# A change to a kernel

A Trainium2 kernel in raw Bass. Each change is traced through the code before it is run; then its result is given, and at the end why.

## The inputs

From the reference program:

~~~python
kernel_name = 'mk_xattn_ffn_d1_seqx_r4_355d5a'
~~~

The reference program's inputs, by name, type and shape:

~~~text
x: float32 [32, 128, 256]
ctx_1024: float32 [32, 128, 256]
L0_xattn_Wq: float32 [256, 256]
L0_xattn_bq: float32 [256]
L0_xattn_Wk: float32 [256, 256]
L0_xattn_bk: float32 [256]
L0_xattn_Wv: float32 [256, 256]
L0_xattn_bv: float32 [256]
L0_xattn_Wo: float32 [256, 256]
L0_xattn_bo: float32 [256]
L0_xattn_alpha: float32 [1, 16, 1, 1]
L0_ffn_Wr: float32 [256, 8]
L0_ffn_W1: float32 [8, 256, 1024]
L0_ffn_b1: float32 [8, 1024]
L0_ffn_W2: float32 [8, 1024, 256]
L0_ffn_b2: float32 [8, 256]
~~~

## The kernel

This version passes the check below. Parts that the changes do not touch are left out, as marked.

~~~python
import itertools
from contextlib import ExitStack
import numpy as np
import concourse.bass as bass
from concourse import mybir
F32, BF16, F16, I32 = mybir.dt.float32, mybir.dt.bfloat16, mybir.dt.float16, mybir.dt.int32
ALU, ACT, AX = mybir.AluOpType, mybir.ActivationFunctionType, mybir.AxisListType
P = 128
NB, D, NH, DK = 32, 256, 16, 16
NP = NB // 2
T = NB * P
DC = D // P
NE, H = 8, 1024
HC = H // P
EPS = 1e-5
TWO = 1
SLOT = TWO * P
NSLOT = 2 * T // SLOT + NE - 1
SOON = 20
SOON_PAIR = 11
REGION = T + SLOT
REC = D + NE + 1
NSPLIT = 3
STRIP = 32
# ... lines 25 to 28 left out
ONE = 1 << 23
LN2 = float(np.log(2.0))
# ... lines 31 to 61 left out
def build(nc, ctx, io):
    (x, c, wq, bq, wk, bk, wv, bv, wo, bo, alpha, wr, w1, b1, w2, b2, out) = io
    sems = {}
    def sig(event):
        name = PLACE[event][0] if event in PLACE else event
        if name not in sems:
            sems[name] = ctx.enter_context(nc.semaphore(name))
        return sems[name]
    def at(event, count):
        _, i, m = PLACE.get(event, ("", 0, 1))
        return sig(event), (count - 1) * m + i + 1
    def dma(event, count):
        return sig(event), 16 * count
# ... lines 75 to 82 left out
    xrec_d = nc.dram_tensor("xrec", [NE * REGION + SLOT, REC], I32).ap()
    w2s_d = nc.dram_tensor("w2s", [NE, P, 2 * HC * D], F16).ap()
    def alloc(stack, name, shape, dt):
        return stack.enter_context(nc.sbuf_tensor(name, shape, dt))
    def bank(name, shape, dt):
        return ctx.enter_context(nc.psum_tensor(name, shape, dt))
    w1s = alloc(ctx, "w1s", [P, NE, 2, DC, H], F16)
    id16 = alloc(ctx, "id16", [P, P], F16)
    ones_f = alloc(ctx, "ones_f", [P, P], F32)
    k1 = alloc(ctx, "k1", [P, NE], I32)
    k2 = alloc(ctx, "k2", [P, NE], I32)
    kb = alloc(ctx, "kb", [P, NE], I32)
# ... lines 95 to 103 left out
    slot_n = alloc(ctx, "slot_n", [1, NSLOT, NE], I32)
    past = alloc(ctx, "past", [1, NSLOT, NE], F32)
    n_past = alloc(ctx, "n_past", [1, NSLOT], F32)
    start = alloc(ctx, "start", [1, NSLOT], F32)
    rowf = alloc(ctx, "rowf", [1, NSLOT], F32)
    slot_e = alloc(ctx, "slot_e", [1, NSLOT], I32)
    slot_row = alloc(ctx, "slot_row", [1, NSLOT], I32)
    mk = alloc(ctx, "mk", [P, NE], I32)
    hsc = alloc(ctx, "hsc", [P, NE], I32)
# ... lines 113 to 118 stand in the diff
    gen = [bank(f"gen{i}", [P, 512], F32) for i in range(3)]
    def turn(what, p):
        return gen[bank_of[place[what, p]]]
    def bank_free(bank, end):
        i = max(i for i in range(end) if bank_of[i] == bank)
        return at(turns[i][2], turns[i][3])
    def pe_turn(pe, what, p):
        i = place[what, p]
# ... lines 127 to 129 left out
    wo_sb = alloc(ctx, "wo_sb", [P, DC, D], F32)
    wr_sb = alloc(ctx, "wr_sb", [P, DC, NE], F32)
# ... lines 132 to 138 left out
    mhalf = alloc(ctx, "mhalf", [P, 1], F32)
# ... lines 140 to 144 left out
    ot = alloc(ctx, "ot", [P, DC, P], F32)
    xres, x1, xn2 = [[alloc(ctx, f"{name}{b}", [P, D], F32) for b in range(2)] for name in ("xres", "x1", "xn2")]
    xn2t = alloc(ctx, "xn2t", [P, DC, P], F32)
# ... lines 148 to 155 left out
    b1ss = alloc(ctx, "b1ss", [P, NE], F32)
# ... lines 157 to 161 left out
    with ExitStack() as a:
        pair = lambda stack, name, shape, dt: [alloc(stack, f"{name}{b}", shape, dt) for b in range(2)]
        wq_sb = alloc(a, "wq_sb", [P, DC, D], F32)
        wk_sb = alloc(a, "wk_sb", [P, DC, D], F32)
        wv_sb = alloc(a, "wv_sb", [P, DC, D], F32)
# ... lines 167 to 169 left out
        bv_sb = alloc(a, "bv_sb", [P, DC], F32)
# ... lines 171 to 182 left out
        cin = pair(a, "cin", [P, 2, DC, P], F32)
        xct = pair(a, "xct", [P, DC, P], F32)
# ... lines 185 to 192 left out
        na = {k: alloc(a, f"na_{k}", [P, 2, 2 * NH], I32 if k in ("mant", "ex") else F32)
              for k in ("mant", "ex", "exf", "ln", "ah", "y", "y2", "n2y2", "rn", "coef", "r1", "r2")}
# ... lines 195 to 213 left out
        def weight_tile(which, ex, part):
            if which == 1:
                return w1s[:, ex:ex + 1, part, :, :].rearrange("p o k h -> p (o k h)")
# ... lines 217 to 219 left out
        def expert_of(eng, s):
            if s == 0:
                eng.wait_ge(*at("soon", 1))
            if s == SOON:
                eng.wait_ge(*at("tables", 1))
            return eng.value_load(slot_e[0:1, s:s + 1], min_val=0, max_val=NE - 1)
        def sync_program(sp):
            def load(b, p):
                row = (2 * p + b) * P
                if p:
                    sp.wait_ge(*at(f"xn{b}", p))
                sp.dma_start(xin[b][:, :], x[row:row + P, :]).then_inc(sig(f"ldx{b}"), 16)
                if p >= 2:
                    sp.wait_ge(*at(f"v{b}", p - 1))
                sp.dma_start(cin[b][:, p % 2, :, :].rearrange("q k t -> q (k t)"), c[row:row + P, :]).then_inc(sig(f"ldc{b}_{p % 2}"), 16)
            def residual(b, p):
                if p:
                    sp.wait_ge(*at(f"x1{b}", p))
                row = (2 * p + b) * P
                sp.dma_start(xres[b][:, :], x[row:row + P, :]).then_inc(sig(f"ldr{b}"), 16)
            def load_weights(p):
# ... lines 241 to 246 left out
                sp.dma_start(wl[:, :].rearrange("q (k h) -> q k h", k=DC if p < NE else HC), src).then_inc(sig("ldw"), 16)
            def store_x1(b, p):
                sp.wait_ge(*at(f"x1{b}", p + 1))
                row = (2 * p + b) * P
                sp.dma_start(out[row:row + P, :], x1[b][:, :]).then_inc(sig(f"stx{b}"), 16)
# ... lines 252 to 259 left out
            def store_w2(p):
                sp.wait_ge(*at("wlo", p + 1))
                sp.dma_start(w2s_d[p - NE:p - NE + 1, :, :].rearrange("o q h -> q (o h)"),
                             wst[:, :, :].rearrange("q s h -> q (s h)")).then_inc(sig("stw"), 16)
# ... lines 264 to 274 left out
            for it in range(-2, NP + 2):
                if NE <= it - 2 < NP - 1:
                    store_w2(it - 2)
                if 1 <= it + 2 < NP:
                    load(0, it + 2)
                if 0 <= it - 1 < NP:
                    residual(1, it - 1)
                    residual(0, it - 1)
# ... lines 283 to 292 left out
                if it == -2:
                    sp.wait_ge(*at("set_pool", 4))
                    for i in range(TWO):
                        row = NE * REGION + i * P
                        sp.dma_start(xrec_d[row:row + P, :], padrec[:, :]).then_inc(sig("set_pad"), 16)
                    sp.wait_ge(*at("set_dve", 2))
                    sp.dma_start(out[T:T + P, :], zrow[:, :]).then_inc(sig("set_pad"), 16)
            def load_records(s):
                j = s % U
                if s >= U:
                    sp.wait_ge(*dma(f"add{j}", s // U))
                row = sp.value_load(slot_row[0:1, s:s + 1], min_val=0, max_val=NE * REGION)
                sp.dma_start(rb[j][:, :], xrec_d[bass.ds(row, SLOT), :]).then_inc(sig(f"ldrec{j}"), 16)
            def load_w2(e):
                sp.dma_start(w2s[:, e, :, :, :].rearrange("q s k d -> q (s k d)"), w2s_d[e, :, :]).then_inc(sig(f"ldw2_{e}"), 16)
            sp.wait_ge(*at("soon", 1))
# ... lines 309 to 329 stand in the diff
                sp.dma_start(xrec_d[bass.ds(row + e * REGION, SLOT), :], padrec[:, :]).then_inc(sig("pad"), 16)
            sp.wait_ge(*dma("pad", NE))
            sp.wait_ge(*dma("set_pad", TWO + 1))
            sp.wait_ge(*dma("scat", 4 * NP))
            sp.wait_ge(*at("tables", 1))
            for s in range(SOON, NSLOT):
                load_records(s)
            for b in range(2):
                sp.wait_ge(*dma(f"stx{b}", NP))
        def tensor_program(pe):
            pe.wait_ge(*at("set_select", 1))
            def norm(b, p):
                g = pe_turn(pe, f"xct{b}", p)
                pe.wait_ge(*at(f"xn{b}", p + 1))
                for k in range(DC):
                    ins = pe.transpose(g[:, k * P:(k + 1) * P], xn[b][:, k * P:(k + 1) * P], idf[:, :])
                ins.then_inc(sig(f"xct{b}"), 1)
            def project(b, p):
                pe.wait_ge(*at(f"xce{b}", p + 1))
                g = pe_turn(pe, f"qk{b}", p)
                if p == 0:
                    pe.wait_ge(*at("set_p", 2 * NSPLIT))
                    pe.wait_ge(*dma("set_w", 3))
                pe.matmul(g[:, :], ones_b[0:RROWS, :], bqp[:, :], start=True, stop=False)
                for k in range(DC):
                    pe.matmul(g[:, 0:D], xct[b][:, k, :], wq_sb[:, k, :], start=False, stop=False)
                pe.wait_ge(*dma(f"ldc{b}_{p % 2}", p // 2 + 1))
                for k in range(DC):
                    ins = pe.matmul(g[:, D:2 * D], cin[b][:, p % 2, k, :], wk_sb[:, k, :], start=False, stop=(k == DC - 1))
                ins.then_inc(sig(f"qk{b}"), 1)
                g = pe_turn(pe, f"v{b}", p)
                for k in range(DC):
                    ins = pe.matmul(g[:, 0:D], cin[b][:, p % 2, k, :], wv_sb[:, k, :], start=(k == 0), stop=(k == DC - 1))
# ... lines 363 to 375 left out
            def biases():
                pe.wait_ge(*dma("set_late", 3))
                pe.transpose(pv_ps[:, 0:NE * HC], b1r[:, :], idf[0:NE * HC, 0:NE * HC])
                pe.wait_ge(*dma("set_b", 2))
                for k in range(DC):
                    ins = pe.matmul(pv_ps[:, P:P + D], bv_sb[:, k:k + 1].to_broadcast([P, P]), wo_sb[:, k, :],
                                    start=(k == 0), stop=(k == DC - 1))
# ... lines 383 to 397 left out
            def factors(n, p):
                b, h = divmod(n, 2)
                if n == 0 and p == 0:
                    pe.wait_ge(*dma("set_uk", 2 * NSPLIT - 1))
                pe.wait_ge(*at(f"rowq{b}", p + 1))
                pe.wait_ge(*dma(f"flat{b}", NSPLIT * (p + 1)))
# ... lines 404 to 422 left out
            def turned(n, i, p):
# ... lines 424 to 426 left out
                g = pe_turn(pe, f"ex{n}{i}", p)
# ... lines 428 to 437 left out
            def values(n, p):
# ... lines 439 to 446 left out
                for i in range(2):
                    pe.wait_ge(*at(f"ex{n}{i}", p + 1))
# ... lines 449 to 454 left out
            def heads_back(b, p):
                g = pe_turn(pe, f"ob{b}", p)
                pe.wait_ge(*at("osb", 2 * p + b + 1))
                for q in range(4):
                    ins = pe.transpose(g[:, q * P:(q + 1) * P], osb[:, q * P:(q + 1) * P], idf[:, :])
                ins.then_inc(sig("ob"), 1)
            def turn_on(b, p):
                g = pe_turn(pe, f"oc{b}", p)
                pe.wait_ge(*at("on", 2 * p + b + 1))
                for k in range(DC):
                    ins = pe.transpose(g[:, k * P:(k + 1) * P], on[:, k * P:(k + 1) * P], idf[:, :])
                ins.then_inc(sig("oc"), 1)
            def project_out(b, p):
                g = pe_turn(pe, f"wo{b}", p)
                if p == 0 and b == 0:
                    pe.wait_ge(*at("set_bo", 2 * NSPLIT))
                pe.matmul(g[:, 0:D], ones_b[0:RROWS, :], bop[:, :], start=True, stop=False)
                pe.wait_ge(*at("ote", 2 * p + b + 1))
                for k in range(DC):
                    ins = pe.matmul(g[:, 0:D], ot[:, k, :], wo_sb[:, k, :], start=False, stop=(k == DC - 1))
                ins.then_inc(sig("wo"), 1)
            def turn_y(b, p):
                g = pe_turn(pe, f"xu{b}", p)
                pe.wait_ge(*at(f"y{b}", p + 1))
                for k in range(DC):
                    ins = pe.transpose(g[:, k * P:(k + 1) * P], xn2[b][:, k * P:(k + 1) * P], idf[:, :])
                ins.then_inc(sig(f"xu{b}"), 1)
            def logits(b, p):
                g = pe_turn(pe, f"lg{b}", p)
                pe.wait_ge(*at("xue", 2 * p + b + 1))
                for k in range(DC):
                    ins = pe.matmul(g[:, 0:NE], xn2t[:, k, :], wr_sb[:, k, :], start=(k == 0), stop=(k == DC - 1))
                ins.then_inc(sig("lg"), 1)
            def ranks(p):
# ... lines 489 to 495 left out
                if p == SOON_PAIR:
                    ins = pe.matmul(g[:, 5 * NE:6 * NE], ones_f[:, :], b1ss[:, :], start=True, stop=True)
                ins.then_inc(sig("rank"), 1)
            def weight_products(p):
                pe.wait_ge(*dma("ldw", p + 1))
# ... lines 501 to 510 left out
            for it in range(-2, NP + 3):
# ... lines 512 to 528 left out
                if 0 <= it - 1 < NP - 1:
                    project_out(0, it - 1)
                if 0 <= it < NP:
                    factors(1, it)
                if 0 <= it - 1 < NP - 1:
                    heads_back(1, it - 1)
# ... lines 535 to 538 left out
                if 0 <= it - 1 < NP - 1:
                    turn_on(1, it - 1)
                    turn_y(0, it - 1)
                if 0 <= it < NP:
                    factors(2, it)
                if 0 <= it - 1 < NP - 1:
                    project_out(1, it - 1)
# ... lines 546 to 553 left out
                if 0 <= it - 1 < NP - 1:
                    logits(0, it - 1)
# ... lines 556 to 560 left out
                if 0 <= it - 1 < NP - 1:
                    turn_y(1, it - 1)
# ... lines 563 to 572 left out
                if 0 <= it - 1 < NP - 1:
                    logits(1, it - 1)
                if 0 <= it + 2 < NP:
                    norm(1, it + 2)
                if 0 <= it < NP:
                    heads_back(0, it)
                    values(2, it)
            W1_BYTES = 2 * 2 * DC * H
            W2_BYTES = 2 * 2 * HC * D
            GROUP = 6
            w1_flat = w1s[:, :, :, :, :].rearrange("p e s k h -> p (e s k h)").bitcast(mybir.dt.uint8)
            w2_flat = w2s[:, :, :, :, :].rearrange("p e s m d -> p (e s m d)").bitcast(mybir.dt.uint8)
            w1_base = nc.lookup_mloc(w1s.name).addr + 2 * (P - 1)
            w2_base = nc.lookup_mloc(w2s.name).addr
            def w1_offset(part, k, m):
                return 2 * ((part * DC + k) * H + m * P)
            def w2_offset(part, m):
# ... lines 590 to 596 stand in the diff
                    pe.wait_ge(*bank_free(1, len(turns)))
                for part in range(2 * DC):
                    ins = pe.transpose(g[:, part * P:(part + 1) * P],
                                       rb[s % U][:, :].bitcast(F16)[:, part * P:(part + 1) * P], id16[:, :])
                ins.then_inc(sig("xtp"), 1)
            def first_addresses(ex):
                for m in range(HC):
                    for k in range(DC):
                        for part in range(2):
                            yield ex * W1_BYTES + (w1_base + w1_offset(part, k, m))
            def second_addresses(ex):
# ... lines 608 to 614 stand in the diff
                    if n >= HBANKS:
                        pe.wait_ge(*at("gel", n - HBANKS + 1))
                    elif n < 2:
                        pe.wait_ge(*at("tw3", NP))
                    else:
                        pe.wait_ge(*at("th3", NP))
                    for m in range(q * HB, (q + 1) * HB):
                        o = (m % HB) * SLOT
                        terms = [(k, wp, xp) for k in range(DC) for wp, xp in ((0, 0), (0, 1), (1, 0))]
                        for t, (k, wp, xp) in enumerate(terms):
# ... lines 625 to 630 stand in the diff
                pe.wait_ge(sig("w2_ready"), ex + 1)
                if s >= 2:
                    pe.wait_ge(*at("yb", s - 1))
                elif s == 0:
                    pe.wait_ge(*at("osb", 2 * NP))
                else:
                    pe.wait_ge(*bank_free(2, len(turns)))
                for m in range(HC):
                    if m % HB == 0:
                        pe.wait_ge(*at("lo", QS * s + m // HB + 1))
                    for t, (wp, hp) in enumerate(((0, 0), (0, 1), (1, 0))):
                        w = w2_flat[:, bass.ds(ex * W2_BYTES + w2_offset(wp, m), 2 * D)].bitcast(F16)
                        ins = pe.matmul(y, hs[s % 3][:, hp, m, :], w, start=(m == 0 and t == 0), stop=(m == HC - 1 and t == 2))
# ... lines 644 to 674 stand in the diff
            for dst, src in ((bqk[:, 0:D], bq), (bqk[:, D:2 * D], bk)):
                act.dma_start(dst, src.partition_broadcast(RROWS)).then_inc(sig("set_v"), 16)
            act.dma_start(al[:, :], alpha.partition_broadcast(P)).then_inc(sig("set_al"), 16)
            act.dma_start(bo_sb[:, :], bo.partition_broadcast(P)).then_inc(sig("set_b"), 16)
            act.dma_start(bv_sb[:, :], bv[:, :]).then_inc(sig("set_b"), 16)
            def x_turned(b, p):
                act.wait_ge(*at(f"xct{b}", p + 1))
                if p:
# ... lines 683 to 723 left out
            def turned(n, i, p):
# ... lines 725 to 729 left out
                act.activation(pt[n % 2][:, i, :], turn(f"ex{n}{i}", p)[:, :], ACT.Exp,
                               scale=escale[:, :]).then_inc(sig(f"ex{n}{i}"), 1)
# ... lines 732 to 742 left out
            def record_high(b, p):
                if p >= 4:
                    act.wait_ge(*dma("scat", 8 * (p // 2 - 1)))
# ... lines 746 to 755 left out
            def weight_high(p):
                act.wait_ge(*at("wsc", p + 1))
                if p > NE:
                    act.wait_ge(*dma("stw", p - NE))
                act.activation(weight_tile(1 if p < NE else 2, p % NE, 0), wl[:, :], ACT.Identity,
                               scale=wsc[:, :].bitcast(F32)).then_inc(sig("whi"), 1)
            for it in range(-1, NP + 3):
# ... lines 763 to 802 left out
                if 0 <= it < NP:
                    factors(0, it)
                    stack(1, it)
                if 0 <= it - 1 < NP:
                    heads_out(1, it - 1)
                if 0 <= it + 1 < NP:
                    squares(1, it + 1)
# ... lines 810 to 819 stand in the diff
                    if n >= HBANKS:
                        act.wait_ge(*at("lo", n - HBANKS + 1))
                    for m in range(q * HB, (q + 1) * HB):
                        o = (m % HB) * SLOT
                        ins = act.activation(h32[n % HBANKS][:, m % HB, :], hbank[n % HBANKS][:, o:o + SLOT], ACT.Gelu,
                                             scale=inv1[:, bass.ds(ex, 1)].bitcast(F32), bias=b1t[:, bass.ds(ex, 1), m])
                    ins.then_inc(sig("gel"), 1)
            def store_x1(b, p):
                act.wait_ge(*at(f"x1{b}", p + 1))
                row = (2 * p + b) * P
# ... lines 830 to 841 stand in the diff
                    route_exp(NP - 1)
        def vector_program(dve):
            steps = 0
            def step(ins):
                nonlocal steps
                steps += 1
                ins.then_inc(sig("own"), 1)
                dve.wait_ge(sig("own"), steps)
            def exponent(src, dst):
                step(dve.tensor_scalar(dst, src.bitcast(I32), 23, None, ALU.logical_shift_right))
                step(dve.tensor_scalar(dst, dst, 129.0, None, ALU.add))
                step(dve.tensor_scalar(dst, dst, 1, None, ALU.logical_shift_right))
            dve.memset(mhalf[:, :], -0.5)
            dve.memset(ones_b[:, :], 1.0).then_inc(sig("set_ones"), 1)
            dve.memset(bqp[:, :], 0.0).then_inc(sig("set_p"), 1)
            def set_biases():
                dve.wait_ge(*dma("set_v", 2))
                dve.wait_ge(*at("set_p", 1))
                for i in range(NSPLIT):
                    row = slice(i * STRIP, i * STRIP + 1)
                    if i + 1 == NSPLIT:
                        dve.tensor_copy(bqp[row, :], bqk[row, :]).then_inc(sig("set_p"), 1)
# ... lines 864 to 866 left out
                    dve.tensor_copy(bqp[row, :], bqt[row, :])
                    dve.tensor_tensor(bqk[:, :], bqk[:, :], bqt[:, :], ALU.subtract).then_inc(sig("set_p"), 1)
                    dve.wait_ge(*at("set_p", 2 * i + 3))
            def set_scales():
                dve.wait_ge(*dma("set_al", 1))
# ... lines 872 to 875 left out
                dve.tensor_scalar(abig[:, :], amax[:, :].bitcast(I32), 255 * ONE, None, ALU.bitwise_and).then_inc(sig("set_a"), 1)
                dve.wait_ge(*at("set_a", 3))
                dve.tensor_scalar(abig[:, :], abig[:, :], float(ONE), None, ALU.add).then_inc(sig("set_a"), 1)
                dve.wait_ge(*at("set_a", 4))
                dve.tensor_scalar(arec[:, :], abig[:, :], -1.0, 254.0 * ONE, ALU.mult, ALU.add)
# ... lines 881 to 887 left out
            def set_buffers():
# ... lines 889 to 898 left out
                for i in range(NE):
                    dve.memset(rank8[:, :, i:i + 1], float(NE - i))
# ... lines 901 to 903 left out
            def set_rest():
# ... lines 905 to 911 left out
                dve.tensor_reduce(b1ss[:, :], b1q[:, :, :], AX.X, ALU.add).then_inc(sig("set_b1"), 1)
                dve.tensor_tensor(bo_sb[:, :], pv_ps[:, P:P + D], bo_sb[:, :], ALU.add).then_inc(sig("set_bo"), 1)
                for i in range(NSPLIT):
                    row = slice(i * STRIP, i * STRIP + 1)
                    dve.wait_ge(*at("set_bo", 2 * i + 1))
                    if i + 1 == NSPLIT:
                        dve.tensor_copy(bop[row, :], bo_sb[row, :]).then_inc(sig("set_bo"), 1)
# ... lines 919 to 921 left out
                    dve.tensor_copy(bop[row, :], bot[row, :])
                    dve.tensor_tensor(bo_sb[0:RROWS, :], bo_sb[0:RROWS, :], bot[:, :], ALU.subtract).then_inc(sig("set_bo"), 1)
# ... lines 924 to 929 left out
            def means(b, p):
                dve.wait_ge(*dma(f"ldx{b}", p + 1))
# ... lines 932 to 943 left out
            def mantissas(p):
# ... lines 945 to 948 left out
                dve.tensor_scalar(na["mant"][:, :, :], n2[:, :, :].bitcast(I32), ONE - 1, 127 * ONE,
                                  ALU.bitwise_and, ALU.bitwise_or).then_inc(sig("mant"), 1)
                step(dve.tensor_scalar(na["ex"][:, :, :], n2[:, :, :].bitcast(I32), 23, None, ALU.logical_shift_right))
                step(dve.tensor_scalar(na["exf"][:, :, :], na["ex"][:, :, :], -127.0, 0.5 * LN2, ALU.add, ALU.mult))
            def logarithms(p):
# ... lines 954 to 969 left out
                step(dve.tensor_tensor(v4(na["r2"]), v4(sgn), part(0), ALU.subtract))
                step(dve.tensor_copy(part(1), v4(na["r2"])))
                step(dve.tensor_tensor(v4(sgn), v4(na["r2"]), part(1), ALU.subtract))
# ... lines 973 to 983 left out
            def rows(p):
                gb = turn("rows_t", p)[:, :].bitcast(BF16)
                dve.wait_ge(*at("rows_t", p + 1))
                for b in range(2):
# ... lines 988 to 990 left out
                    if p:
                        dve.wait_ge(*dma(f"flat{b}", NSPLIT * p))
# ... lines 993 to 1009 left out
            def heads_back(b, p):
                m = 2 * p + b + 1
                g = turn(f"ob{b}", p)[:, :].rearrange("p (q j c) -> p q j c", q=4, j=4)
                dve.wait_ge(*at("ob", m))
                dve.reciprocal(rz[:, :, :], g[:, :, :, DK]).then_inc(sig("rz"), 1)
                dve.wait_ge(*at("rz", m))
                if m > 1:
                    dve.wait_ge(*at("oc", m - 1))
                for h in range(2):
                    ins = dve.tensor_tensor(
                        on[:, h * P:(h + 1) * P].rearrange("p (a j d) -> p a j d", a=4, d=DK),
                        g[:, :, 2 * h:2 * h + 2, 0:DK],
                        rz[:, :, 2 * h:2 * h + 2].unsqueeze(3).to_broadcast([P, 4, 2, DK]), ALU.mult)
                ins.then_inc(sig("on"), 1)
            def residual(b, p):
                dve.wait_ge(*at("wo", 2 * p + b + 1))
                dve.wait_ge(*dma(f"ldr{b}", p + 1))
                if p:
                    dve.wait_ge(*dma(f"stx{b}", p))
                    dve.wait_ge(*at(f"y{b}", p))
                dve.tensor_tensor(x1[b][:, :], turn(f"wo{b}", p)[:, 0:D], xres[b][:, :], ALU.add).then_inc(sig(f"x1{b}"), 1)
                dve.wait_ge(*at(f"x1{b}", p + 1))
                statistics(x1[b][:, :], b, "lm")
            def logits(b, p):
                dve.wait_ge(*at("lg", 2 * p + b + 1))
                if p >= 2:
                    dve.wait_ge(*at("rd", p // 2))
                dve.tensor_scalar(r["l"][:, 2 * (p % 2) + b, :], turn(f"lg{b}", p)[:, 0:NE], 1.0 / X_SCALE, None,
                                  ALU.mult).then_inc(sig(f"rl_{b}"), 1)
# ... lines 1039 to 1047 left out
            def choose(p):
# ... lines 1049 to 1053 left out
                dve.tensor_tensor(rs["d"][:, :], rs["l2"][:, :], rs["l1"][:, :], ALU.subtract).then_inc(sig("rd"), 1)
# ... lines 1055 to 1063 left out
            def shares(p):
# ... lines 1065 to 1071 left out
                if m >= 2:
                    dve.wait_ge(*dma("scat", 8 * (m - 1)))
                dve.tensor_tensor(rec[m % 2][:, :, :].bitcast(F32)[:, :, D:D + NE], f("w1"), f("w2"), ALU.add)
                for t in range(4):
                    ins = dve.tensor_scalar(rec[m % 2][:, t, D + NE:D + NE + 1], tok[:, :], float(t * P), None, ALU.add)
                ins.then_inc(sig("rtok"), 1)
                dve.wait_ge(*at("rtok", m + 1))
                step(dve.tensor_scalar(tok[:, :], tok[:, :], float(4 * P), None, ALU.add))
            def positions(p):
# ... lines 1081 to 1085 left out
                if p == SOON_PAIR:
                    step(dve.tensor_scalar(b1ss[:, :], g[:, 5 * NE:6 * NE], 2.0 ** -60, None, ALU.max))
# ... lines 1088 to 1094 left out
                if m:
                    dve.wait_ge(*dma("scat", 8 * m))
# ... lines 1097 to 1100 left out
            def slots(first, n, cumulated, weights):
# ... lines 1102 to 1107 left out
                step(dve.tensor_tensor(start[:, 0:n], f_n[:, :, 0], start[:, 0:n], ALU.subtract))
                if first:
                    step(dve.tensor_scalar(start[:, 0:n], start[:, 0:n], taken[0:1, 0:1], None, ALU.add))
                step(dve.tensor_scalar(start[:, 0:n], start[:, 0:n], float(SLOT), None, ALU.mult))
                step(dve.scalar_tensor_tensor(rowf[:, 0:n], n_past[:, 0:n], float(REGION), start[:, 0:n], ALU.mult, ALU.add))
                step(dve.tensor_scalar(slot_row[:, own], rowf[:, 0:n], float(NE * REGION), None, ALU.min))
                return dve.tensor_scalar(slot_e[:, own], n_past[:, 0:n], float(NE - 1), None, ALU.min)
            def soon_tables():
                step(dve.tensor_copy(tiles_i[:, :], cnt_f[:, :]))
                step(dve.tensor_scalar(tiles_i[:, :], tiles_i[:, :], SLOT.bit_length() - 1, None, ALU.logical_shift_right))
# ... lines 1118 to 1120 left out
                step(dve.tensor_scalar(ends[:, :], ends[:, :], float(SOON), None, ALU.min))
                dve.tensor_copy(taken[:, 0:1], ends[:, 0:1])
                step(dve.tensor_tensor(taken[:, 1:NE], ends[:, 1:NE], ends[:, 0:NE - 1], ALU.subtract))
                dve.memset(shift[:, NE - 1:NE], 0.0)
                step(dve.tensor_tensor(shift[:, 0:NE - 1], taken[:, 1:NE], taken[:, 0:NE - 1], ALU.subtract))
                step(dve.tensor_copy(slot_n[:, :, :].bitcast(F32), slot_n[:, :, :]))
                slots(0, SOON, ends, taken).then_inc(sig("soon"), 1)
# ... lines 1128 to 1134 left out
            def weight_low(p):
                dve.wait_ge(*at("whi", p + 1))
                if p > NE:
                    dve.wait_ge(*dma("stw", p - NE))
                which = 1 if p < NE else 2
                dve.scalar_tensor_tensor(weight_tile(which, p % NE, 1), wl[:, :], wsc[:, :].bitcast(F32),
                                         weight_tile(which, p % NE, 0), ALU.mult, ALU.subtract).then_inc(sig("wlo"), 1)
            def weight_exponent(p):
                dst = k1 if p < NE else k2
# ... lines 1144 to 1146 left out
                exponent(wcl[:, :], wkk[:, :])
                dve.tensor_copy(dst[:, p % NE:p % NE + 1], wkk[:, :])
                dve.tensor_scalar(wsc[:, :], wkk[:, :], -float(ONE), 268.0 * ONE, ALU.mult, ALU.add).then_inc(sig("wsc"), 1)
            for it in range(-2, NP + 3):
                if 0 <= it - 1 < NP:
                    heads_back(0, it - 1)
                if 0 <= it - 3 < NP - 1 and it % 2 == 0:
                    shares(it - 3)
                    positions(it - 3)
                if 0 <= it - 2 < NP - 1 and it % 2:
# ... lines 1157 to 1163 stand in the diff
                if 0 <= it < NP:
                    scores(0, it)
                if 0 <= it - 1 < NP - 1:
                    residual(0, it - 1)
                    heads_back(1, it - 1)
                if 0 <= it + 1 < NP:
                    squares(1, it + 1)
# ... lines 1171 to 1174 left out
                if 0 <= it - 1 < NP - 1:
                    residual(1, it - 1)
# ... lines 1177 to 1183 left out
                if 0 <= it - 1 < NP - 1:
                    logits(0, it - 1)
                if 0 <= it + 1 < NP:
                    logarithms(it + 1)
                if 0 <= it < NP:
                    weight_exponent(it)
                if 0 <= it + 1 < NP:
                    unit_coefficients(it + 1)
                    rows(it + 1)
                if 0 <= it < NP:
# ... lines 1194 to 1208 stand in the diff
                step(dve.tensor_scalar(tiles_i[:, :], tiles_i[:, :], SLOT.bit_length() - 1, None, ALU.logical_shift_right))
                step(dve.tensor_copy(tiles[:, :], tiles_i[:, :]))
                step(dve.tensor_tensor(tiles[:, :], tiles[:, :], taken[:, :], ALU.subtract))
                step(dve.tensor_tensor_scan(ends[:, :], unit[:, :], tiles[:, :], 0.0, ALU.mult, ALU.add))
                step(dve.tensor_tensor(weight[:, :], tiles[:, :], shift[:, :], ALU.subtract))
                slots(SOON, NSLOT - SOON, ends, weight).then_inc(sig("tables"), 1)
            def take_records(s):
                dve.wait_ge(*at("xtp", s + 1))
                if s >= 2:
                    dve.wait_ge(*at("mm1", QS * (s - 1)))
                dve.tensor_copy(xt[s % 2][:, :, :, :].rearrange("p s k t -> p (s k t)"),
                                xt_bank[:, 0:2 * DC * SLOT // 2].bitcast(F16)).then_inc(sig("xte"), 1)
            def split_hidden(s, ex):
                scale = hsc[:, bass.ds(ex, 1)].bitcast(F32)
                for q in range(QS):
                    n = QS * s + q + 1
                    dve.wait_ge(*at("gel", n))
                    if s >= 3:
                        dve.wait_ge(*at("mm2", s - 2))
                    hi = hs[s % 3][:, 0, q * HB:(q + 1) * HB, :].rearrange("p m t -> p (m t)")
                    lo = hs[s % 3][:, 1, q * HB:(q + 1) * HB, :].rearrange("p m t -> p (m t)")
                    h = h32[(n - 1) % HBANKS][:, :, :].rearrange("p m t -> p (m t)")
                    dve.tensor_scalar(hi, h, scale, None, ALU.mult).then_inc(sig("hi"), 1)
                    dve.wait_ge(*at("hi", n))
                    dve.scalar_tensor_tensor(lo, h, scale, hi, ALU.mult, ALU.subtract).then_inc(sig("lo"), 1)
            def weigh(s, ex):
                j = s % U
                dve.wait_ge(*at("mm2", s + 1))
                if s == 0:
                    dve.wait_ge(*dma("ldb2", 1))
                if s:
                    dve.wait_ge(*at("yw", s))
                dve.scalar_tensor_tensor(yb[:, :], ybank[s % 2][:, 0:D], inv2[:, bass.ds(ex, 1)].bitcast(F32),
                                         b2s[:, bass.ds(ex, 1), :].rearrange("p o d -> p (o d)"),
                                         ALU.mult, ALU.add).then_inc(sig("yb"), 1)
                dve.wait_ge(*at("yb", s + 1))
                if s >= 2:
# ... lines 1246 to 1269 stand in the diff
                if s == 1:
                    choose(NP - 1)
                if s == 2:
                    counts(NP - 1)
                if s == 5:
                    shares(NP - 1)
                if s == 6:
                    positions(NP - 1)
                if s == 7:
                    last_tables()
        def gpsimd_program(pool):
            for m in (idf, idb, negb):
                ins = pool.memset(m[:, :], 0.0)
# ... lines 1283 to 1288 left out
            def set_selectors():
# ... lines 1290 to 1292 left out
                pool.iota(io8[:, :, :], [[0, 4], [REGION, NE]], base=0, channel_multiplier=0)
                pool.iota(slot_n[:, :, :], [[1, NSLOT], [0, NE]], base=0, channel_multiplier=0)
# ... lines 1295 to 1307 left out
            def norm(b, p):
                _, mv, var, rstd = norm_bufs["ln"][b]
                pool.wait_ge(*at(f"ln{b}ve", p + 1))
                pool.tensor_tensor(rstd[:, :], var[:, :], mhalf[:, :], ALU.pow).then_inc(sig(f"ln{b}rs"), 1)
# ... lines 1312 to 1314 left out
                pool.tensor_scalar(xn[b][:, :], xin[b][:, :], mv[:, 0:1], rstd[:, :], ALU.subtract,
# ... lines 1316 to 1318 left out
            def norm_again(b, p):
                _, mv, var, rstd = norm_bufs["lm"][b]
                pool.wait_ge(*at(f"lm{b}ve", p + 1))
                pool.tensor_tensor(rstd[:, :], var[:, :], mhalf[:, :], ALU.pow).then_inc(sig(f"lm{b}rs"), 1)
# ... lines 1323 to 1327 left out
                pool.tensor_scalar(xn2[b][:, :], x1[b][:, :], mv[:, 0:1], rstd[:, :], ALU.subtract,
                                   ALU.mult).then_inc(sig(f"y{b}"), 1)
            def split_max(n, p):
# ... lines 1331 to 1336 left out
                pool.tensor_tensor(mhl[h][:, 1, :], tm[h][:, :], mhl[h][:, 0, :], ALU.subtract).then_inc(sig(f"ml{n}"), 1)
            def record_low(b, p):
                pool.wait_ge(*at(f"rh{b}", p + 1))
                row = rec[p // 2 % 2][:, 2 * (p % 2) + b, :].bitcast(F16)
                pool.tensor_tensor(row[:, D:2 * D], xn2[b][:, :], row[:, 0:D], ALU.subtract).then_inc(sig(f"rl{b}"), 1)
# ... lines 1342 to 1356 left out
            def scatter(t, i, p):
# ... lines 1358 to 1362 left out
                pool.indirect_dma_start(xrec_d[:, :], bass.IndirectOffsetOnAxis(ap=idx[:, i, t:t + 1], axis=0),
                                        rec[m % 2][:, t, :], None).then_inc(sig("scat"), 16)
            for it in range(-2, NP + 3):
# ... lines 1366 to 1390 left out
                    scatter(2, 1, it - 3)
                    scatter(3, 0, it - 3)
                    scatter(3, 1, it - 3)
                if 0 <= it + 1 < NP:
                    units(it + 1)
                if 0 <= it < NP:
                    split_max(3, it)
# ... lines 1398 to 1403 stand in the diff
                if s == 0:
                    for b in range(2):
                        pool.wait_ge(*dma(f"stx{b}", SOON_PAIR + 1))
                if s == SOON:
                    for b in range(2):
# ... lines 1409 to 1414 stand in the diff
                norm_again(b, NP - 1)
            for b in range(2):
                record_low(b, NP - 1)
            for s in range(NSLOT):
                add(s)
                if 5 <= s < 9:
                    for i in range(2):
                        scatter(s - 5, i, NP - 1)
            pool.wait_ge(*dma("scat", 4 * NP))
            for j in range(U):
                pool.wait_ge(*dma(f"add{j}", (NSLOT - 1 - j) // U + 1))
    U = 10
# ... lines 1427 to 1432 stand in the diff
        h32 = [alloc(f, f"h32_{i}", [P, HB, SLOT], F32) for i in range(HBANKS)]
# ... lines 1434 to 1441 stand in the diff
        with nc.Block() as block:
            @block.tensor
            def _(eng): tensor_program(eng)
            @block.scalar
            def _(eng): scalar_program(eng)
            @block.vector
            def _(eng): vector_program(eng)
# ... lines 1449 to 1455 left out
def kernel(**inputs):
# ... lines 1457 to 1460 left out
    for name in INPUTS:
        a = np.asarray(inputs[name])
        if name == "L0_xattn_bv":
            a = a.reshape(DC, P).T
        shape = (T, D) if name in ("x", "ctx_1024") else (NH,) if name == "L0_xattn_alpha" else a.shape
        if name == "ctx_1024":
            a = a.reshape(NB, P, DC, P).transpose(0, 3, 2, 1)
        arrays[name] = np.ascontiguousarray(a.reshape(shape))
        args.append(nc.dram_tensor(name, shape, F32, kind="ExternalInput").ap())
    args.append(nc.dram_tensor("out", (T + P, D), F32, kind="ExternalOutput").ap())
# ... lines 1471 to 1474 left out
~~~

## The check

Each version is built for the chip and then run in the instruction-level simulator with its race detector on. The run must end, and the outputs must be finite and agree with the reference within bounds. A version can fail by a data race, a semaphore race, a deadlock, NaN or inf, wrong values, a read of memory that it has not written, or a refusal by the build. The simulator fills memory that was never written with NaN and refuses most reads of bytes that still belong to an earlier tile. The race detector takes semaphore waits and drains, with what follows from them, as order. Queue order serves between TensorE's matmuls and transposes, except in the row-tile case below; on another engine it does not order a compute instruction's write after an earlier compute instruction's read, whatever the distance. It also counts as data races, when nothing orders them, two engines on one PSUM bank and 32-partition quadrant, reads included; two matmuls from different row tiles of one tiling mode into one bank and quadrant; and two Pool instructions in which different Q7 cores both read or both write the same 16 partitions, the cores being counted from each operand's start partition. A wait on an engine's compute instruction covers its earlier compute instructions. Most reads of SBUF or PSUM bytes last written under another tensor's name are refused, padding included.

## Change 1, to the kernel above

~~~diff
--- before.py
+++ after.py
@@ -113,6 +113,7 @@
     inv1 = alloc(ctx, "inv1", [P, NE], I32)
     inv2 = alloc(ctx, "inv2", [P, NE], I32)
     cnt_i = alloc(ctx, "cnt_i", [P, NE], I32)
+    gelu_one = alloc(ctx, "gelu_one", [P, 1], F32)
     s_ps = bank("s_ps", [P, 2, 512], F32)
     u_ps = bank("u_ps", [P, 1024], F32)
     pv_ps = bank("pv_ps", [P, 512], F32)
@@ -309,21 +310,22 @@
             sp.wait_ge(*dma("scat", 4 * (SOON_PAIR + 1)))
             for b in range(2):
                 sp.wait_ge(*at(f"v{b}", NP))
-            for s in range(U - 1):
+            for s in range(U):
                 load_records(s)
-            store_w2(NP - 1)
             sp.wait_ge(*at("pv3", NP))
-            for e in range(NE - 1):
+            for e in range(W2_SOON):
                 load_w2(e)
                 if e == 0:
                     sp.dma_start(b2s[:, :, :], b2.partition_broadcast(P)).then_inc(sig("ldb2"), 16)
-            sp.wait_ge(*dma("stw", NE))
-            load_w2(NE - 1)
             for e in range(NE):
+                if e == 2:
+                    store_w2(NP - 1)
+                if e == W2_SOON:
+                    sp.wait_ge(*dma("stw", NE))
+                    for late in range(W2_SOON, NE):
+                        load_w2(late)
                 sp.wait_ge(*dma(f"ldw2_{e}", 1))
                 sp.sem_inc(sig("w2_ready"), 1)
-            for s in range(U - 1, SOON):
-                load_records(s)
             sp.wait_ge(*at("cnt_i", 1))
             for e in range(NE):
                 row = sp.value_load(cnt_i[0:1, e:e + 1], min_val=0, max_val=T)
@@ -590,7 +592,10 @@
                 return 2 * (part * HC + m) * D
             def turn_records(s):
                 g = xt_bank[:, 0:2 * DC * SLOT // 2].bitcast(F16)
-                pe.wait_ge(*dma(f"ldrec{s % U}", s // U + 1))
+                if U <= s < SOON:
+                    pe.wait_ge(*dma(f"ldsoon{s % 5}", 1 if s < U + 5 else 2))
+                else:
+                    pe.wait_ge(*dma(f"ldrec{s % U}", s // U if s >= SOON else 1))
                 if s:
                     pe.wait_ge(*at("xte", s))
                 else:
@@ -608,7 +613,7 @@
                 for m in range(HC):
                     for part in range(2):
                         yield ex * W2_BYTES + (w2_base + w2_offset(part, m))
-            def first_product(s, ex):
+            def first_product(s, ex, ahead=()):
                 for q in range(QS):
                     pe.wait_ge(*at("xte", s + 1))
                     n = QS * s + q
@@ -625,6 +630,8 @@
                             w = w1_flat[:, bass.ds(ex * W1_BYTES + w1_offset(wp, k, m), 2 * P)].bitcast(F16)
                             ins = pe.matmul(hbank[n % HBANKS][:, o:o + SLOT], w, xt[s % 2][:, xp, k, :],
                                             start=(t == 0), stop=(t == len(terms) - 1))
+                        for address in itertools.islice(ahead, 2 * DC):
+                            pe.to_reg(address)
                     ins.then_inc(sig("mm1"), 1)
             def second_product(s, ex, ahead):
                 y = ybank[s % 2][:, 0:D]
@@ -644,31 +651,39 @@
                     for address in itertools.islice(ahead, GROUP):
                         pe.to_reg(address)
                 ins.then_inc(sig("mm2"), 1)
+            experts = [expert_of(pe, 0)]
+            for address in first_addresses(experts[0]):
+                pe.to_reg(address)
+            turn_records(0)
             project_out(0, NP - 1)
+            experts.append(expert_of(pe, 1))
+            turn_records(1)
+            first_product(0, experts[0], first_addresses(experts[1]))
             heads_back(1, NP - 1)
-            for s in range(3):
-                turn_records(s)
-            experts = [expert_of(pe, s) for s in range(3)]
-            first_product(0, experts[0])
+            turn_records(2)
+            experts.append(expert_of(pe, 2))
+            first_product(1, experts[1], first_addresses(experts[2]))
             turn_on(1, NP - 1)
-            first_product(1, experts[1])
-            project_out(1, NP - 1)
-            turn_y(0, NP - 1)
             for s in range(NSLOT):
                 if s + 3 < NSLOT:
                     turn_records(s + 3)
-                if s + 2 < NSLOT:
-                    first_product(s + 2, experts[2])
+                if s + 2 < NSLOT - 1:
+                    first_product(s + 2, experts[2], second_addresses(experts[0]) if s == 0 else ())
+                if s == NSLOT - 2:
+                    first_product(s + 1, experts[1], second_addresses(experts[0]))
                 if s == 0:
+                    project_out(1, NP - 1)
+                    turn_y(0, NP - 1)
+                if s == 1:
                     logits(0, NP - 1)
                     turn_y(1, NP - 1)
-                if s == 1:
+                if s == 2:
                     logits(1, NP - 1)
                 if s == 4:
                     ranks(NP - 1)
                 if s + 3 < NSLOT:
                     experts.append(expert_of(pe, s + 3))
-                later = second_addresses(experts[1]) if s + 1 < NSLOT else ()
+                later = second_addresses(experts[1]) if s + 1 < NSLOT and s != NSLOT - 3 else ()
                 second_product(s, experts[0], itertools.chain(later, first_addresses(experts[3]) if s + 3 < NSLOT else ()))
                 experts.pop(0)
         def scalar_program(act):
@@ -810,10 +825,11 @@
                     v_out(1, it + 1)
                 if 0 <= it < NP:
                     factors(1, it)
+            act.activation(gelu_one[:, :], mhalf[:, :], ACT.Gelu)
             def gelu(s):
                 ex = expert_of(act, s)
                 if s == 0:
-                    act.wait_ge(*at("scales", 1))
+                    act.wait_ge(*at("inv1", 1))
                 for q in range(QS):
                     n = QS * s + q
                     act.wait_ge(*at("mm1", n + 1))
@@ -830,12 +846,12 @@
                 act.dma_start(out[row:row + P, :], x1[b][:, :]).then_inc(sig(f"stx{b}"), 16)
             for s in range(NSLOT):
                 gelu(s)
-                if s == 0:
+                if s == 1:
                     o_turned(1, NP - 1)
-                if s == 1:
+                if s == 2:
                     store_x1(0, NP - 1)
                     record_high(0, NP - 1)
-                if s == 2:
+                if s == 3:
                     record_high(1, NP - 1)
                     store_x1(1, NP - 1)
                 if s == 5:
@@ -1157,7 +1173,7 @@
                     choose(it - 2)
                 if 0 <= it + 2 < NP:
                     means(0, it + 2)
-                if 0 <= it - 1 < NP:
+                if 0 <= it - 1 < NP - 1:
                     weight_low(it - 1)
                 if 0 <= it - 2 < NP - 1 and it % 2:
                     counts(it - 2)
@@ -1194,15 +1210,6 @@
                     scores(3, it)
                 if 0 <= it - 1 < NP - 1:
                     logits(1, it - 1)
-            exponent(b1ss[:, :], kb[:, :])
-            step(dve.tensor_scalar(mk[:, :], k1[:, :], 4.0, None, ALU.add))
-            step(dve.tensor_tensor(mk[:, :], mk[:, :], kb[:, :], ALU.max))
-            step(dve.tensor_scalar(mk[:, :], mk[:, :], 1.0, None, ALU.add))
-            step(dve.tensor_scalar(hsc[:, :], mk[:, :], -float(ONE), 268.0 * ONE, ALU.mult, ALU.add))
-            step(dve.tensor_scalar(inv1[:, :], k1[:, :], 25.0, float(ONE), ALU.subtract, ALU.mult))
-            step(dve.tensor_tensor(inv2[:, :], mk[:, :], k2[:, :], ALU.add))
-            dve.tensor_scalar(inv2[:, :], inv2[:, :], 155.0, float(ONE), ALU.subtract, ALU.mult).then_inc(sig("scales"), 1)
-            dve.wait_ge(*at("scales", 1))
             def last_tables():
                 dve.tensor_copy(cnt_i[:, :], cnt_f[:, :]).then_inc(sig("cnt_i"), 1)
                 step(dve.tensor_scalar(tiles_i[:, :], cnt_f[:, :], float(SLOT - 1), None, ALU.add))
@@ -1246,24 +1253,40 @@
                     dve.wait_ge(*dma(f"add{(s - 2) % U}", (s - 2) // U + 1))
                 dve.tensor_scalar(yw[s % 2][:, :], yb[:, :], rb[j][:, D:D + NE].bitcast(F32)[:, bass.ds(ex, 1)],
                                   None, ALU.mult).then_inc(sig("yw"), 1)
+            def hidden_scales():
+                exponent(b1ss[:, :], kb[:, :])
+                step(dve.tensor_scalar(mk[:, :], k1[:, :], 4.0, None, ALU.add))
+                step(dve.tensor_tensor(mk[:, :], mk[:, :], kb[:, :], ALU.max))
+                step(dve.tensor_scalar(mk[:, :], mk[:, :], 1.0, None, ALU.add))
+                step(dve.tensor_scalar(hsc[:, :], mk[:, :], -float(ONE), 268.0 * ONE, ALU.mult, ALU.add))
+                step(dve.tensor_tensor(inv2[:, :], mk[:, :], k2[:, :], ALU.add))
+                dve.tensor_scalar(inv2[:, :], inv2[:, :], 155.0, float(ONE), ALU.subtract, ALU.mult).then_inc(sig("scales"), 1)
+            take_records(0)
+            dve.tensor_scalar(inv1[:, :], k1[:, :], 25.0, float(ONE), ALU.subtract, ALU.mult).then_inc(sig("inv1"), 1)
+            take_records(1)
+            hidden_scales()
+            experts = [expert_of(dve, s) for s in range(2)]
             residual(0, NP - 1)
-            heads_back(1, NP - 1)
-            take_records(0)
-            take_records(1)
-            experts = [expert_of(dve, s) for s in range(2)]
             split_hidden(0, experts[0])
             take_records(2)
-            residual(1, NP - 1)
+            heads_back(1, NP - 1)
             split_hidden(1, experts[1])
             for s in range(NSLOT):
                 if s + 3 < NSLOT:
                     take_records(s + 3)
-                if s == 0:
-                    logits(0, NP - 1)
-                if s + 2 < NSLOT:
+                if s == NSLOT - 3:
+                    experts.append(expert_of(dve, s + 2))
+                if s + 2 < NSLOT - 1:
                     experts.append(expert_of(dve, s + 2))
                     split_hidden(s + 2, experts[2])
+                if s == NSLOT - 2:
+                    split_hidden(s + 1, experts[1])
+                if s == 0:
+                    weight_low(NP - 1)
                 if s == 1:
+                    residual(1, NP - 1)
+                    logits(0, NP - 1)
+                if s == 2:
                     logits(1, NP - 1)
                 weigh(s, experts[0])
                 experts.pop(0)
@@ -1398,6 +1421,12 @@
                 if 0 <= it - 2 < NP - 1 and it % 2:
                     scatter(0, 0, it - 2)
                     scatter(0, 1, it - 2)
+            def load_records(s):
+                j = s % U
+                if s >= U + 5:
+                    pool.wait_ge(*dma(f"ldsoon{s % 5}", 1))
+                row = pool.value_load(slot_row[0:1, s:s + 1], min_val=0, max_val=NE * REGION)
+                pool.dma_start(rb[j][:, :], xrec_d[bass.ds(row, SLOT), :]).then_inc(sig(f"ldsoon{s % 5}"), 16)
             def add(s):
                 j = s % U
                 pool.wait_ge(*at("yw", s + 1))
@@ -1409,6 +1438,8 @@
                         pool.wait_ge(*dma(f"stx{b}", NP))
                 if s:
                     pool.wait_ge(*dma(f"add{(s - 1) % U}", (s - 1) // U + 1))
+                    if s - 1 + U < SOON:
+                        load_records(s - 1 + U)
                 pool.indirect_dma_start(out[:, :], bass.IndirectOffsetOnAxis(ap=rb[j][:, D + NE:D + NE + 1], axis=0),
                                         yw[s % 2][:, :], None, compute_op=ALU.add).then_inc(sig(f"add{j}"), 16)
             for b in range(2):
@@ -1427,6 +1458,7 @@
     HB = 4
     QS = HC // HB
     HBANKS = 4
+    W2_SOON = 5
     with ExitStack() as f:
         rb = [alloc(f, f"rb{i}", [P, REC], I32) for i in range(U)]
         xt = [alloc(f, f"xt{i}", [P, 2, DC, SLOT], F16) for i in range(2)]
@@ -1434,8 +1466,8 @@
         hs = [alloc(f, f"hs{i}", [P, 2, HC, SLOT], F16) for i in range(3)]
         yw = [alloc(f, f"yw{i}", [P, D], F32) for i in range(2)]
         yb = alloc(f, "yb", [P, D], F32)
+        b2s = alloc(f, "b2s", [P, NE, D], F32)
         w2s = alloc(f, "w2s_sb", [P, NE, 2, HC, D], F16)
-        b2s = alloc(f, "b2s", [P, NE, D], F32)
         hbank = [s_ps[:, 0, :], s_ps[:, 1, :], u_ps[:, 0:512], u_ps[:, 512:1024]]
         xt_bank = gen[1]
         ybank = [pv_ps, gen[2]]
~~~

### Trace

1. Hunks in diff order.
- New `gelu_one` [P,1] F32.
- SP: ten early records instead of nine, five early `load_w2`, `store_w2(NP - 1)` moved inside the `w2_ready` loop, and no SP loads for slots 10..19.
- PE `turn_records`: waits `ldsoon{s%5}` for slots 10..19, `ldrec` counts renumbered.
- PE `first_product`: prefills address registers.
- PE tail: turns of `gen` reordered; `project_out(1)` and `turn_y(0)` at s=0, `logits(0)` and `turn_y(1)` at s=1, `logits(1)` at s=2.
- ACT: dummy Gelu, wait on `inv1`, `o_turned`/`store_x1`/`record_high` one slot later.
- DVE: `weight_low(NP-1)`, scales, `residual`, `heads_back`, `logits` moved.
- Pool: `load_records` inside `add`.
- `W2_SOON = 5`; `b2s` placed before `w2s`.

2. `act.activation(gelu_one[:, :], mhalf[:, :], ACT.Gelu)`. `mhalf` is the first DVE memset. ACT has by then waited on DVE events of the main loop (`at("wsc", p + 1)`), and a wait covers the earlier instructions of that engine. Closed. Nothing reads `gelu_one`.

3. Record counts. SLOT=128, NSLOT=64+7=71, U=10. SP fills slots 0..9, each `ldrec{j}` at 16. Pool's `add(s)` for s=1..10 loads s-1+10, so 10..19. Slots 10..14 bring `ldsoon0..4` to 16; slot 15 first waits `dma("ldsoon0", 1)`, then gives 32. PE waits 1 for s<15, else 2. Slot 20: SP waits `add0` at 2, `ldrec0` reaches 32, and PE waits s//U=2. Slot 70 waits 7, after 0, 20, 30, ..., 70. The counts agree.

4. Is the Pool load into `rb[j]` ordered after the readers of slot s-1? Pool has waited `add{(s-1)%U}` for the scatter that reads the offsets, and `yw` for DVE's read of the share, which follows `xtp`, hence PE's transposes. `slot_row` and the rows in DRAM are covered by the chain yw, mm2, xtp, ldrec0, SP's `scat` wait. Closed.

5. `load_w2(0..4)` now precedes the `wlo` wait. Does DRAM `w2s_d[0..4]` have its order? `weight_low(14)` at it=15 waits `dma("stw", 6)`, and DVE's `scores(3, 15)` follow it on the way to `pv3` NP, on which SP waits. The printed part of that chain is consistent. The rest, including where `wl` and `wst` lie under `w2s`, is left out, as is what lies under `rb[9]`. With `b2s` first, the three late experts hold 24 KiB at the end of the stack, while `wl` and `wst` take 8 KiB each. No fault follows from the printed lines.

6. `hidden_scales`: the final write of `inv2` has no own wait. `residual(0)` follows and contains `dve.wait_ge(*at(f"x1{b}", p + 1))`, a wait on a later DVE instruction, which covers `inv2` before `weigh(0)`. `hsc` is a `step`. ACT reads only `inv1`, behind `inv1` 1. Closed.

7. Start of the tail.
- PE: turn 0, `project_out(0)`, turn 1, fp 0, `heads_back(1)`, turn 2, fp 1, `turn_on(1)`.
- DVE: take 0, take 1, scales, `residual(0)`, split 0, take 2, `heads_back(1)`, split 1.
- take 2 needs xtp 3 and mm1 2; both precede on PE. turn 3 needs xte 3.

This runs if the last turn in bank 1 comes before `project_out(0)`; `bank_of` is left out, so that stays open. The same holds for `turn_y(0)`: were it in the bank of `wo1`, it would wait on `residual(1)`, which DVE now does only after `weigh(0)`. Also open.

8. `weight_low(NP - 1)` at DVE s=0 precedes `weigh(0)`. For an expert of 2 or more, `second_product(0)` needs `w2_ready` beyond `store_w2`, which needs wlo 16. DVE reaches it after split 2, which needs gel 6, which needs fp 2 on PE, before `second_product(0)`. No cycle.

9. Last slots. PE at s=68 skips fp 70; at s=69 it runs `first_product(70, experts[1])` with experts [69, 70]. DVE appends expert 70 at s=68 and does `split_hidden(70, experts[1])` at s=69, with mm2 68 already met. The indices agree. Prefill: fp 0 makes 4 addresses per m and uses 4, so live registers stay near 32.

10. DVE's routing of the last pair. The moved lines are `if s == 1: residual(1, NP - 1); logits(0, NP - 1)` and `if s == 2: logits(1, NP - 1)`, then `weigh(s, experts[0])` and `experts.pop(0)`. The lines after the hunk are untouched: `if s == 1: choose(NP - 1)`, `if s == 2: counts(NP - 1)`. Does `choose(15)` still come after both logits? Before the change, s=0 gave `logits(0)`, s=1 gave `logits(1)`, then `choose` at the end of s=1. Now the order at s=1 is `residual(1)`, `logits(0)`, `weigh(1)`, `choose(15)`, and `logits(1, 15)` comes only at s=2.

11. Does `choose(15)` need `logits(1, 15)`? That call writes `r["l"][:, 2 * (p % 2) + b, :]` = column 3 of four and increments `rl_1` to its 16th count. `choose` subtracts all of `rs["l1"]` from `rs["l2"]`, over the four columns of pairs 14 and 15, and signals `rd`. Column 3 at that moment still holds pair 13. So the consumer precedes its producer on one in-order queue, on every schedule.

12. What form does it take? The first lines of `choose` (1049 to 1053) are left out. DVE needs a wait or an explicit drain between a write and its own read; the Trainium skill's VectorE page says the automatic DRAIN after every DVE op does not make a same-engine read after write safe. So `logits` increments `rl_0` and `rl_1`, kept per `b`, and the natural place for the waits is the head of `choose`. With a wait for `rl_1` at count 16, DVE stops at the end of s=1 for an increment that its own later `logits(1, 15)` would give. DVE then never does take 5, PE stops at its next `xte`, and ACT and Pool follow. If the waits instead stand in lines 1039 to 1047, `choose` takes pair 13's values for the last 128 tokens, and the output is wrong.

13. Other engines' moves. PE `logits(1)` at s=2 and ACT `record_high(1)` at s=3 after `gelu(3)` are consistent with `residual(1)` at DVE s=1. Only `choose` was left in its old slot.

14. Weighing. The certain fault is `choose(NP - 1)` at s=1 ahead of `logits(1, NP - 1)` at s=2 on the same engine. A wait on `rl_1` makes it a hang; stale logits are the second form. The open bank questions of step 7 would also end in a hang. The forecast is a deadlock, with DVE waiting on its own later instruction.

Verdict before the run: it deadlocks (chance of passing: 4 in 100).

### Result

The version deadlocked.

~~~text
DeadlockException: Deadlock detected!
simulate(): machine quiescent with 25 timeline(s) still parked — deadlock:
  core 0 I-21506: parked on SemWait { wait: SyncWait { sync_type: semaphore, id: 173, ant_name: Some("mm1"), wait_mode: sem_ge_imm, wait_value: Some(11), wait_reg: None }, receive_overhead_ns: 4 }
  core 0 I-29434: parked on SemWait { wait: SyncWait { sync_type: semaphore, id: 165, ant_name: Some("rl_1"), wait_mode: sem_ge_imm, wait_value: Some(16), wait_reg: None }, receive_overhead_ns: 7 }
  core 0 I-34046: parked on SemWait { wait: SyncWait { sync_type: semaphore, id: 227, ant_name: Some("yw"), wait_mode: sem_ge_imm, wait_value: Some(3), wait_reg: None }, receive_overhead_ns: 8 }
  core 0 I-35230: parked on SemWait { wait: SyncWait { sync_type: semaphore, id: 234, ant_name: Some("cnt_i"), wait_mode: sem_ge_imm, wait_value: Some(1), wait_reg: None }, receive_overhead_ns: 0 }
[cut]
~~~

## Trying a fix

Steps 10 to 12 found this fault: I-29434 is DVE's wait for `rl_1` at 16, likely in `choose(NP - 1)`, while `logits(1, NP - 1)` now stands at s=2. The repair must run `choose` after that call, still ahead of `counts`, keeping the change's later logits.

~~~diff
--- before.py
+++ after.py
@@ -1291,7 +1291,6 @@
                 weigh(s, experts[0])
                 experts.pop(0)
-                if s == 1:
+                if s == 2:
                     choose(NP - 1)
-                if s == 2:
                     counts(NP - 1)
                 if s == 5:
~~~

At s=2 `logits(1, NP - 1)` gives `rl_1` its 16th count before `choose` runs. PE has its `logits(1)` ahead of `second_product(2)`, so `weigh(2)` closes no cycle. `counts` still precedes PE's `ranks` at s=4, and `choose` likely precedes ACT's `route_exp`. The new risk is `choose` directly ahead of `counts`; the main loop has nearly that order. A race in the later slots, hidden until now by the hang, is the larger doubt. Chance of passing: 83 in 100.

The patched version passed the check.

The run confirms that `choose` after `logits(1, NP - 1)` ends the hang and that no later race was hidden; the patched version was not run on a chip. It cures the fault and keeps every line of the change. It gives up having the s=2 calls of `take_records`, `split_hidden` and `weigh` between `choose` and `counts`. DVE's `logits(1, NP - 1)` back at s=1 is another place, untried. Placing the wait in `choose`, and `choose` ahead of `route_exp`, rested on left-out lines.

## Why change 1 failed

An engine cannot pass a wait whose increment stands later in its own program; this follows from the code. The Trainium skill's TensorE page calls VectorE's queue strict FIFO, so a chip would hang too (not run). Before the change, DVE ran `logits(1, NP - 1)` and `choose(NP - 1)` in one trip in that order, and only this placement protected the wait.

The trace in hindsight. Steps 10 and 11 decided it. Step 13 is false where it says "Only `choose` was left in its old slot": `counts(NP - 1)` also stayed, at s=2, where the patched version leaves it, directly behind `choose`. `shares`, `positions` and `last_tables` kept s=5, 6 and 7.

Step 12 rested on left-out lines and gave two forms; the message settles the hang and the count of 16.

The bank doubts of step 7 close: `mm1` parked at 11 means ten counts were given, so PE got past `project_out(0)` and `turn_y(0)`. Pool's wait for `yw` 3 comes after `add(1)` had `yw` 2, so DVE got past that part of `weigh(1)`. The patched version keeps those same turns and ends. Step 5's left-out overlaps raised no error there either.

To carry over. When a software-pipelined tail shifts a producer call to a later trip, check every consumer on the same engine, including untouched `if s == ...` lines below the hunk, for a call that now comes before its producer.
